# A change to a kernel

A Trainium2 kernel in raw Bass. Each change is traced through the code before it is run; then its result is given, and at the end why.

## The inputs

From the reference program:

~~~python
kernel_name = 'mk_xattn_ffn_d1_seqx_r8_6cf414'
~~~

The reference program's inputs, by name, type and shape:

~~~text
x: float32 [2, 512, 128]
ctx_1024: float32 [2, 77, 128]
L0_xattn_Wq: float32 [128, 128]
L0_xattn_bq: float32 [128]
L0_xattn_Wk: float32 [128, 128]
L0_xattn_bk: float32 [128]
L0_xattn_Wv: float32 [128, 128]
L0_xattn_bv: float32 [128]
L0_ffn_gate_w: float32 [128, 8]
L0_ffn_gate_b: float32 [8]
L0_ffn_w1: float32 [8, 128, 512]
L0_ffn_b1: float32 [8, 512]
L0_ffn_w2: float32 [8, 512, 128]
L0_ffn_b2: float32 [8, 128]
~~~

## The kernel

This version passes the check below. Parts that the changes do not touch are left out, as marked.

~~~python
from contextlib import ExitStack
import concourse.bass as bass
from concourse import mybir
F32 = mybir.dt.float32
BF16 = mybir.dt.bfloat16
F16 = mybir.dt.float16
U32 = mybir.dt.uint32
I32 = mybir.dt.int32
ALU = mybir.AluOpType
ACT = mybir.ActivationFunctionType
AX_X = mybir.AxisListType.X
P = 128
EPS = 1e-5
LOG_TINY = -87.33654
BIG = 4096.0
def xattn_moe_kernel(nc, x, ctx_in, Wq, bq, Wk, bk, Wv, bv, gate_w, gate_b, w1, b1, w2, b2, out):
    B, SQ, D = x.shape
    SKV = ctx_in.shape[1]
    E, _, H = w1.shape
    N = B * SQ
    I = SQ // P
    T = B * I
    S = E - 1
    J = S + T
    C = H // P
    SCALE = 1.0 / float(D) ** 0.5
    EXT = D + E
    ROW = EXT + 2
    RING = 8
    NB2 = E * D // P
    LOG_I, LOG_T, LOG_SQ = (n.bit_length() - 1 for n in (I, T, SQ))
    assert D == P and H == C * P and SKV <= P and B == 2 and E == 8 and T == S + 1
    assert (I, T, SQ) == (1 << LOG_I, 1 << LOG_T, 1 << LOG_SQ)
    rows_dram = nc.dram_tensor("token_rows", [N, ROW], F32).ap()
    b2_dram = nc.dram_tensor("b2_parts", [3, E * D], BF16).ap()
    with ExitStack() as ctx:
        def sb(name, shape, dt=F32):
            return ctx.enter_context(nc.sbuf_tensor(name, shape, dt))
        def sem(name):
            return ctx.enter_context(nc.semaphore(name))
        bank = [ctx.enter_context(nc.psum_tensor(f"bank{i}", [P, 512], F32)) for i in range(8)]
        x_sb = sb("x_sb", [P, B, I, EXT])
        ctx_sb = sb("ctx_sb", [SKV, B, D])
        wq_sb, wk_sb, wv_sb = sb("wq_sb", [P, D]), sb("wk_sb", [P, D]), sb("wv_sb", [P, D])
        bq_sb, bk_sb, bv_sb = sb("bq_sb", [P, 1]), sb("bk_sb", [P, 1]), sb("bv_sb", [1, D])
        bv_col = sb("bv_col", [P, 1])
        gw_sb, gb_sb = sb("gw_sb", [P, E]), sb("gb_sb", [P, E])
        w1_sb = sb("w1_sb", [P, S, H])
        w2_sb = sb("w2_sb", [P, S, C, D])
        b1_sb, b1T = sb("b1_sb", [E * C, P]), sb("b1T", [P, E, C])
        w1_more, w2_more = sb("w1_more", [P, T, H]), sb("w2_more", [P, T, C, D])
        b1_more, b2_more = sb("b1_more", [P, T, C]), sb("b2_more", [3, T, D], BF16)
        b2_sb = sb("b2_sb", [P, NB2])
        ident = sb("ident", [P, P])
        centre = sb("centre", [P, P])
        before = sb("before", [P, P], BF16)
        ones_bf = sb("ones_bf", [P, P], BF16)
# ... lines 58 to 73 left out
        stats, mv, varp, rstd = sb("stats", [P, T, 6]), sb("mv", [P, T, 2]), sb("varp", [P, T]), sb("rstd", [P, T])
        std = sb("std", [P, T])
        shift, mean_n = sb("shift", [P, T]), sb("mean_n", [P, T])
        xn, xT = sb("xn", [P, B, I, D]), sb("xT", [P, B, I, P])
        p_sb, pn_sb = sb("p_sb", [P, B, I, SKV]), sb("pn_sb", [P, B, I, SKV])
        smax, nsmax, ssum, sinv = (sb(n, [P, B, I]) for n in ("smax", "nsmax", "ssum", "sinv"))
        pT = sb("pT", [SKV, B, I, P])
# ... lines 81 to 103 left out
        emptyv = sb("emptyv", [P, J])
        row_int, part_p, part_b, part_i, part_pb = (sb(n, [P, J], I32) for n in ("row_int", "part_p", "part_b", "part_i", "part_pb"))
        part_ie = sb("part_ie", [P, J])
        part = sb("part", [P, 3, NB2], BF16)
        rest = sb("rest", [P, 2, NB2])
        b2_rows = sb("b2_rows", [3, E * D], BF16)
        gat = sb("gat", [P, J, ROW])
        xs, xsT = sb("xs", [P, 2, D]), sb("xsT", [P, 2, P])
        hT = sb("hT", [P, 2, C, P])
        y_sb = sb("y_sb", [P, J, D])
        x_loaded = [sem(f"x_loaded{b}") for b in range(B)]
        ctx_loaded, wq_loaded, wk_loaded, wv_loaded = (sem(n) for n in (
            "ctx_loaded", "wq_loaded", "wk_loaded", "wv_loaded"))
        bk_loaded, gate_loaded, experts_loaded, b1_loaded = (sem(n) for n in (
            "bk_loaded", "gate_loaded", "experts_loaded", "b1_loaded"))
        bq_loaded, gw_loaded, bv_col_loaded = sem("bq_loaded"), sem("gw_loaded"), sem("bv_col_loaded")
        b2_loaded, b2_stored, b2_ready = sem("b2_loaded"), sem("b2_stored"), sem("b2_ready")
        pool_chain, dve_chain = sem("pool_chain"), sem("dve_chain")
        ident_ready, consts_ready, centre_ready, ones_bf_ready, ones_row_ready, warm_ready = (sem(n) for n in (
            "ident_ready", "consts_ready", "centre_ready", "ones_bf_ready", "ones_row_ready", "warm_ready"))
# ... lines 124 to 128 left out
        act_xn_ready, dve_xn_ready, xT_ps, xT_ready = sem("act_xn_ready"), sem("dve_xn_ready"), sem("xT_ps"), sem("xT_ready")
        s_ps, max_ready, p_ready, pT_ps, pT_ready = (sem(n) for n in (
            "s_ps", "max_ready", "p_ready", "pT_ps", "pT_ready"))
        pn_ready, x1_ps, stats_ready = sem("pn_ready"), sem("x1_ps"), sem("stats_ready")
        xg_ready, x1_ready, zd_ready, ez_ready = (sem(n) for n in ("xg_ready", "x1_ready", "zd_ready", "ez_ready"))
        pick_ready, weight_ready, esum_ready = sem("pick_ready"), sem("weight_ready"), sem("esum_ready")
        lo_f_ready, away_ready, act_hot_ready = sem("lo_f_ready"), sem("away_ready"), sem("act_hot_ready")
        lo_ready, pool_hot_ready, means_ready = sem("lo_ready"), sem("pool_hot_ready"), sem("means_ready")
        chosen_ready, rank_ps, hot_ready, slot_ps = (sem(n) for n in (
            "chosen_ready", "rank_ps", "hot_ready", "slot_ps"))
        parts_ready, rows_ready, rows_stored = sem("parts_ready"), sem("rows_ready"), sem("rows_stored")
        src_ready, dst_ready, table_ready = sem("src_ready"), sem("dst_ready"), sem("table_ready")
        gathered = [sem(f"gathered{k}") for k in range(RING)]
        more_loaded = [sem(f"more_loaded{k}") for k in range(T)]
        late_stored = [sem(f"late_stored{j}") for j in range(T, J)]
        xs_ready, xsT_ps, xsT_ready, y_ps, y_ready, y_stored = (sem(n) for n in (
            "xs_ready", "xsT_ps", "xsT_ready", "y_ps", "y_ready", "y_stored"))
        act_h_ps, act_h_ready, dve_h_ps, dve_h_ready = (sem(n) for n in (
            "act_h_ps", "act_h_ready", "dve_h_ps", "dve_h_ready"))
        x_dram = x.rearrange("b (p i) d -> b p i d", i=I)
        rows_store = rows_dram.rearrange("(p t) c -> p t c", t=T)
        out_dram = out.rearrange("b s d -> (b s) d")
        s_bank, pT_bank, xT_bank = [bank[0], bank[1]], [bank[2], bank[3]], [bank[6], bank[7]]
        def s_tile(b, i, n=SKV + E):
            return s_bank[b][:, i * (SKV + E):i * (SKV + E) + n]
        def x1_tile(b, i):
            return bank[4 + 2 * b + i // 2][:, (i % 2) * EXT:(i % 2 + 1) * EXT]
        def w1_of(j, c):
            return (w1_sb[:, j] if j < S else w1_more[:, j - S])[:, c * P:(c + 1) * P]
        def w2_of(j, c):
            return w2_sb[:, j, c, :] if j < S else w2_more[:, j - S, c, :]
        def b1_of(j, c):
            return b1T[:, j + 1, c:c + 1] if j < S else b1_more[:, j - S, c:c + 1]
        def b2_of(j):
            return b2_rows[:, (j + 1) * D:(j + 2) * D] if j < S else b2_more[:, j - S, :]
        xsT_bank = [bank[6], bank[0]]
        act_h_bank, dve_h_bank = [bank[4], bank[2]], [bank[5], bank[3]]
        y_bank = [bank[7], bank[1]]
        HALF = C // 2
        ACT_XN = 1
        POOL_HOT, ACT_HOT = 3, 2
        WARM = [28, 9, 0, 14, 4, 2, 0, 50, 34, 34, 2]
        def is_a_tile(eng, tiles, j):
            return eng.If(tiles > j)
        block = ctx.enter_context(nc.Block())
        @block.sync
        def _(sp):
            sp.dma_start(x_sb[:, 0, :, 0:D], x_dram[0]).then_inc(x_loaded[0], 16)
            sp.dma_start(ctx_sb[:, :, :], ctx_in.rearrange("b s d -> s b d")).then_inc(ctx_loaded, 16)
            sp.dma_start(wq_sb[:, :], Wq).then_inc(wq_loaded, 16)
            sp.dma_start(x_sb[:, 1, :, 0:D], x_dram[1]).then_inc(x_loaded[1], 16)
            sp.dma_start(bq_sb[:, :], bq.rearrange("(d a) -> d a", a=1)).then_inc(bq_loaded, 16)
            sp.dma_start(wv_sb[:, :], Wv).then_inc(wv_loaded, 16)
            sp.dma_start(bv_col[:, :], bv.rearrange("(d a) -> d a", a=1)).then_inc(bv_col_loaded, 16)
            sp.dma_start(bv_sb[:, :], bv.rearrange("(a d) -> a d", a=1)).then_inc(wv_loaded, 16)
            sp.dma_start(gb_sb[:, :], gate_b.rearrange("(a e) -> a e", a=1).to_broadcast([P, E])).then_inc(gate_loaded, 16)
            sp.dma_start(b2_sb[:, :], b2.rearrange("e d -> (e d)").rearrange("(p f) -> p f", p=P)).then_inc(b2_loaded, 16)
            sp.dma_start(b1_sb[:, :], b1.rearrange("e (c q) -> (e c) q", q=P)).then_inc(b1_loaded, 16)
            for lo_e, hi_e in ((1, E // 2), (E // 2, E)):
                sp.dma_start(w1_sb[:, lo_e - 1:hi_e - 1], w1[lo_e:hi_e].rearrange("e d h -> d e h")).then_inc(experts_loaded, 16)
                for e in range(lo_e, hi_e):
                    sp.dma_start(w2_sb[:, e - 1], w2[e].rearrange("(c p) d -> p c d", p=P)).then_inc(experts_loaded, 16)
            sp.wait_ge(parts_ready, 1)
            sp.dma_start(b2_dram.rearrange("j (p f) -> p j f", p=P), part[:, :, :]).then_inc(b2_stored, 16)
            sp.wait_ge(b2_stored, 16)
            sp.dma_start(b2_rows[:, :], b2_dram).then_inc(b2_ready, 16)
            for b in range(B):
                sp.wait_ge(x1_ready, 2 * (b + 1))
                sp.dma_start(rows_store[:, b * I:(b + 1) * I, 0:EXT], rows[:, b, :, 0:EXT]).then_inc(rows_stored, 16)
            sp.wait_ge(means_ready, B)
            sp.wait_ge(rows_ready, 1)
            sp.dma_start(rows_store[:, :, EXT:], rows[:, :, :, EXT:].rearrange("p b i c -> p (b i) c")).then_inc(rows_stored, 16)
            sp.wait_ge(table_ready, 1)
            tiles = sp.value_load(table[0:1, T:T + 1], min_val=T, max_val=J)
            def fetch_weights(k):
                e = sp.value_load(table[0:1, k:k + 1], min_val=0, max_val=E - 1)
                here = more_loaded[k]
                sp.dma_start(w1_more[:, k, :], w1[bass.ds(e, 1)].rearrange("e d h -> d (e h)")).then_inc(here, 16)
                sp.dma_start(w2_more[:, k], w2[bass.ds(e, 1)].rearrange("e (c p) d -> p (e c) d", p=P)).then_inc(here, 16)
                sp.dma_start(b1_more[:, k, :], b1T[:, bass.ds(e, 1), :].rearrange("p e c -> p (e c)")).then_inc(here, 16)
                sp.dma_start(b2_more[:, k, :], b2_dram.rearrange("j (e d) -> j e d", e=E)[:, bass.ds(e, 1)]
                             .rearrange("j e d -> j (e d)")).then_inc(here, 16)
            sp.wait_ge(gathered[1], 16)
            fetch_weights(0)
            with ExitStack() as more:
                for j in range(T, J):
                    more.enter_context(sp.If(tiles > j))
                    fetch_weights(j - S)
            sp.wait_ge(y_stored, 16 * T)
            with ExitStack() as more:
                for j in range(T, J):
                    more.enter_context(sp.If(tiles > j))
                    sp.wait_ge(late_stored[j - T], 16)
        @block.gpsimd
        def _(pool):
            made = [0]
            def step(ins):
                made[0] += 1
                ins.then_inc(pool_chain, 1)
# ... lines 228 to 242 left out
            def inverse_root(src, dst, b, at):
                pool.wait_ge(var_ready, at)
                t = slice(b * I, (b + 1) * I)
                pool.tensor_tensor(dst[:, t], src[:, t], half[:, :], ALU.pow).then_inc(rstd_ready, 1)
# ... lines 247 to 257 left out
                last = pool.iota(at, pattern=pattern, base=base, channel_multiplier=scale,
                                 allow_small_or_imprecise_dtypes=True)
            last.then_inc(consts_ready, 1)
            pool.wait_ge(b2_loaded, 16)
            step(pool.tensor_copy(part[:, 0], b2_sb[:, :]))
            pool.wait_ge(pool_chain, made[0])
            step(pool.tensor_tensor(rest[:, 0], b2_sb[:, :], part[:, 0], ALU.subtract))
            pool.wait_ge(pool_chain, made[0])
            step(pool.tensor_copy(part[:, 1], rest[:, 0]))
            pool.wait_ge(pool_chain, made[0])
            step(pool.tensor_tensor(rest[:, 1], rest[:, 0], part[:, 1], ALU.subtract))
            pool.wait_ge(pool_chain, made[0])
            pool.tensor_copy(part[:, 2], rest[:, 1]).then_inc(parts_ready, 1)
            for b in range(B):
                inverse_root(varp2, rstd2, b, B + b + 1)
            pool.wait_ge(weight_ready, 1)
            step(pool.tensor_tensor(weighted[:, :], weight[:, :], rstd2[:, :], ALU.mult))
            pool.wait_ge(pool_chain, made[0])
            pool.wait_ge(esum_ready, 1)
            pool.tensor_tensor(rows[:, :, :, EXT + 1], weighted[:, :].rearrange("p (b i) -> p b i", b=B),
                               inv_esum[:, :].rearrange("p (b i) -> p b i", b=B), ALU.mult).then_inc(rows_ready, 1)
            pool.wait_ge(lo_ready, 1)
            for t in range(T - POOL_HOT, T):
                ins = pool.tensor_scalar(lo_hot[:, t, :], lo_iota[:, :], lo[:, t:t + 1], None, ALU.is_equal)
            ins.then_inc(pool_hot_ready, 1)
            def gather(j):
                pool.indirect_dma_start(gat[:, j, :], None, rows_dram,
                                        bass.IndirectOffsetOnAxis(src_row[:, j:j + 1], 0)).then_inc(gathered[j % RING], 16)
            def scatter(j):
                pool.wait_ge(y_ready, j + 1)
                pool.indirect_dma_start(out_dram, bass.IndirectOffsetOnAxis(dst_row[:, j:j + 1], 0), y_sb[:, j, :], None,
                                        bounds_check=N - 1, oob_is_err=False).then_inc(
                                            y_stored if j < T else late_stored[j - T], 16)
# ... lines 291 to 297 left out
            def gather_ahead(j):
                pool.wait_ge(gathered[j % RING], 16 * (j // RING))
                gather(j)
# ... lines 301 to 313 left out
        def _(act):
            act.wait_ge(warm_ready, 1)
            act.activation(warm[:, :], warm[:, :], ACT.Exp)
            act.dma_start(wk_sb[:, :], Wk).then_inc(wk_loaded, 16)
            act.dma_start(bk_sb[:, :], bk.rearrange("(d a) -> d a", a=1)).then_inc(bk_loaded, 16)
            act.dma_start(gw_sb[:, :], gate_w).then_inc(gw_loaded, 16)
            act.wait_ge(ctxT_ps, 1)
            act.copy(ctxT[:, :, :], bank[0][:, 0:B * SKV].rearrange("p (b s) -> p b s", b=B)).then_inc(ctxT_ready, 1)
            act.wait_ge(kT_ps, 1)
            act.wait_ge(bk_loaded, 16)
            act.activation(kT[:, :, :], bank[2][:, 0:B * SKV].rearrange("p (b s) -> p b s", b=B), ACT.Identity,
                           bias=bk_sb[:, 0:1]).then_inc(kT_ready, 1)
            def normalize(b):
                act.wait_ge(x_loaded[b], 16)
                act.wait_ge(shift_ready, b + 1)
                for i in range(ACT_XN):
                    t = b * I + i
                    act.activation(xn[:, b, i], x_sb[:, b, i, 0:D], ACT.Identity, bias=shift[:, t:t + 1],
                                   scale=rstd[:, t:t + 1]).then_inc(act_xn_ready, 1)
            normalize(0)
            act.wait_ge(xT_ps, 1)
            act.copy(xT[:, 0], xT_bank[0][:, :].rearrange("p (i q) -> p i q", i=I)).then_inc(xT_ready, 1)
            act.wait_ge(sw_ps, 1)
            act.copy(score_w[:, :, 0:SKV], bank[3][:, 0:B * SKV].rearrange("p (b s) -> p b s", b=B)).then_inc(
                score_w_ready, 1)
            act.wait_ge(vT_ps, 1)
            act.wait_ge(bv_col_loaded, 16)
            act.activation(vT[:, :, :], bank[2][:, 0:B * SKV].rearrange("p (b s) -> p b s", b=B), ACT.Identity,
                           bias=bv_col[:, 0:1]).then_inc(vT_ready, 1)
            normalize(1)
            def exp_scores(b):
                act.wait_ge(max_ready, b + 1)
                for i in range(I):
                    act.activation(p_sb[:, b, i], s_tile(b, i, SKV), ACT.Exp, bias=nsmax[:, b, i:i + 1], scale=SCALE,
                                   accum_out=ssum[:, b, i:i + 1]).then_inc(p_ready, 1)
            exp_scores(0)
            exp_scores(1)
            act.wait_ge(pT_ps, 2)
            act.wait_ge(pT_ready, 1)
            act.copy(pT[:, 1], pT_bank[1][0:SKV, :].rearrange("p (i q) -> p i q", i=I)).then_inc(pT_ready, 1)
            for k in range(2 * B):
                act.wait_ge(stats_ready, k + 1)
# ... lines 356 to 367 left out
            def copy_xsT(j):
                act.wait_ge(xsT_ps, j + 1)
                act.copy(xsT[:, j % 2], xsT_bank[j % 2][:, 0:P]).then_inc(xsT_ready, 1)
            def relu_half(j):
                if j >= S:
                    act.wait_ge(more_loaded[j - S], 64)
                act.wait_ge(act_h_ps, j + 1)
                for c in range(HALF):
                    act.activation(hT[:, j % 2, c], act_h_bank[j % 2][:, c * P:(c + 1) * P], ACT.Relu,
                                   bias=b1_of(j, c)).then_inc(act_h_ready, 1)
            act.wait_ge(table_ready, 1)
            tiles = act.value_load(table[0:1, T:T + 1], min_val=T, max_val=J)
            def step_and_next(j):
                if j + 1 < T:
                    copy_xsT(j + 1)
                    relu_half(j)
                elif j + 1 < J:
                    with act.If(tiles > j + 1):
                        copy_xsT(j + 1)
                        relu_half(j)
                        step_and_next(j + 1)
                    with act.Else():
                        relu_half(j)
                else:
                    relu_half(j)
# ... lines 393 to 396 left out
        def _(dve):
            made = [0]
            def step(ins):
                made[0] += 1
                ins.then_inc(dve_chain, 1)
                return made[0]
            def settled(at=None):
                dve.wait_ge(dve_chain, made[0] if at is None else at)
            def over_e(a, n=E):
                return a.unsqueeze(2).to_broadcast([a.shape[0], a.shape[1], n])
            def over_t(a, n=T):
                return a.unsqueeze(1).to_broadcast([a.shape[0], n, a.shape[1]])
            def variance(src, b, stats, mv, varp):
                for i in range(I):
                    last = step(dve.bn_stats(stats[:, b * I + i, :], src(i)))
                for i in range(I):
                    settled(last - I + 1 + i)
                    step(dve.bn_aggr(mv[:, b * I + i, :], stats[:, b * I + i, :]))
                settled()
                t = slice(b * I, (b + 1) * I)
                dve.tensor_scalar(varp[:, t], mv[:, t, 1], EPS, None, ALU.add).then_inc(var_ready, 1)
            def row_shift(b):
                ts = slice(b * I, (b + 1) * I)
                dve.wait_ge(rstd_ready, b + 1)
                step(dve.tensor_tensor(mean_n[:, ts], mv[:, ts, 0], rstd[:, ts], ALU.mult))
                settled()
                dve.tensor_scalar(shift[:, ts], mean_n[:, ts], -1.0, 1.0, ALU.mult, ALU.add).then_inc(shift_ready, 1)
            def normalize(t):
                dve.tensor_scalar(xn[:, t // I, t % I], x_sb[:, t // I, t % I, 0:D], rstd[:, t:t + 1], shift[:, t:t + 1],
                                  ALU.mult, ALU.add).then_inc(dve_xn_ready, 1)
            dve.memset(warm[:, :], 0.0).then_inc(warm_ready, 1)
            dve.wait_ge(x_loaded[0], 16)
            variance(lambda i: x_sb[:, 0, i, 0:D], 0, stats, mv, varp)
            row_shift(0)
            dve.wait_ge(shift_ready, 1)
            for t in range(ACT_XN, I):
# ... lines 433 to 435 left out
            settled()
            dve.wait_ge(wqT_ps, 1)
            dve.tensor_scalar(wqT[:, :], bank[1][:, 0:P], bq_share[:, 0:1], None, ALU.add).then_inc(wqT_ready, 1)
            dve.wait_ge(gwc_ps, 1)
            dve.tensor_copy(score_w[:, :, SKV:], over_t(bank[4][:, 0:E], B)).then_inc(gwc_ready, 1)
            dve.wait_ge(x_loaded[1], 16)
            variance(lambda i: x_sb[:, 1, i, 0:D], 1, stats, mv, varp)
            row_shift(1)
            dve.wait_ge(shift_ready, 2)
            for t in range(I + ACT_XN, T):
                normalize(t)
            step(dve.tensor_tensor(std[:, :], varp[:, :], rstd[:, :], ALU.mult))
            def row_max(b):
                dve.wait_ge(s_ps, b + 1)
                step(dve.tensor_reduce(smax[:, b], s_bank[b][:, 0:I * (SKV + E)].rearrange(
                    "p (i s) -> p i s", i=I)[:, :, 0:SKV], AX_X, ALU.max))
                settled()
                dve.tensor_scalar(nsmax[:, b], smax[:, b], -SCALE, None, ALU.mult).then_inc(max_ready, 1)
            def softmax(b):
                dve.wait_ge(p_ready, I * (b + 1))
                step(dve.reciprocal(sinv[:, b], ssum[:, b]))
                dve.tensor_tensor(x_sb[:, b, :, D:], s_bank[b][:, 0:I * (SKV + E)].rearrange(
                    "p (i s) -> p i s", i=I)[:, :, SKV:], over_e(std[:, b * I:(b + 1) * I]), ALU.mult).then_inc(xg_ready, 1)
                settled()
                dve.tensor_tensor(pn_sb[:, b], p_sb[:, b], over_e(sinv[:, b], SKV), ALU.mult).then_inc(pn_ready, 1)
            row_max(0)
            dve.wait_ge(xT_ps, 2)
            dve.wait_ge(xT_ready, 1)
            dve.tensor_copy(xT[:, 1], xT_bank[1][:, :].rearrange("p (i q) -> p i q", i=I)).then_inc(xT_ready, 1)
            dve.wait_ge(v_ps, 1)
            dve.tensor_copy(v_sb[:, :, :], bank[3][0:SKV, 0:B * EXT].rearrange("p (b d) -> p b d", b=B))
            dve.tensor_copy(b1T[:, :, :], bank[3][:, B * EXT:B * EXT + E * C].rearrange("p (e c) -> p e c", c=C)).then_inc(v_ready, 1)
            softmax(0)
            row_max(1)
            dve.wait_ge(pT_ps, 1)
            dve.tensor_copy(pT[:, 0], pT_bank[0][0:SKV, :].rearrange("p (i q) -> p i q", i=I)).then_inc(pT_ready, 1)
            softmax(1)
            for b in range(B):
                for i in range(I):
# ... lines 475 to 477 left out
                    if i % 2 == 1:
                        ins.then_inc(stats_ready, 1)
                for i in range(I):
                    t = b * I + i
# ... lines 482 to 485 left out
                ts = slice(b * I, (b + 1) * I)
                dve.tensor_scalar(varp2[:, ts], mv2[:, ts, 1], EPS, None, ALU.add).then_inc(var_ready, 1)
                dve.tensor_copy(rows[:, b, :, EXT], mv2[:, ts, 0]).then_inc(means_ready, 1)
            dve.wait_ge(gate_loaded, 16)
# ... lines 490 to 578 left out
            settled()
            dve.tensor_tensor(dst_row[:, :], part_pb[:, :], part_ie[:, :], ALU.add).then_inc(dst_ready, 1)
            def scale_rows(j):
                dve.wait_ge(gathered[j % RING], 16 * (j // RING + 1))
                dve.tensor_scalar(xs[:, j % 2], gat[:, j, 0:D], gat[:, j, EXT:EXT + 1], gat[:, j, EXT + 1:EXT + 2], ALU.subtract,
                                  ALU.mult).then_inc(xs_ready, 1)
            def relu_half(j):
                if j >= S:
                    dve.wait_ge(more_loaded[j - S], 64)
                dve.wait_ge(dve_h_ps, j + 1)
                for c in range(HALF, C):
                    dve.tensor_scalar(hT[:, j % 2, c], dve_h_bank[j % 2][:, (c - HALF) * P:(c - HALF + 1) * P],
                                      b1_of(j, c), 0.0, ALU.add, ALU.max).then_inc(dve_h_ready, 1)
            def add_residual(j):
                dve.wait_ge(y_ps, j + 1)
                dve.tensor_tensor(y_sb[:, j, :], y_bank[j % 2][:, 0:D], gat[:, j, 0:D], ALU.add).then_inc(y_ready, 1)
            def step_and_next(j):
                if j + 1 < T:
                    scale_rows(j + 1)
                    relu_half(j)
                    if j:
                        add_residual(j - 1)
                elif j + 1 < J:
                    with dve.If(tiles > j + 1):
                        scale_rows(j + 1)
                        relu_half(j)
                        add_residual(j - 1)
                        step_and_next(j + 1)
                    with dve.Else():
                        finish(j)
                else:
                    finish(j)
            def finish(j):
                relu_half(j)
                add_residual(j - 1)
                add_residual(j)
            dve.wait_ge(table_ready, 1)
            tiles = dve.value_load(table[0:1, T:T + 1], min_val=T, max_val=J)
            scale_rows(0)
            for j in range(T):
                step_and_next(j)
        @block.tensor
        def _(pe):
            def keep_warm(n, to):
                for _ in range(n):
                    pe.matmul(to[:, 0:P], ones_bf[:, :], ones_bf[:, :], start=True, stop=True)
            pe.wait_ge(ones_bf_ready, 1)
            keep_warm(WARM[0], bank[7])
            pe.wait_ge(ident_ready, 1)
            pe.wait_ge(ctx_loaded, 16)
            for b in range(B):
                ins = pe.transpose(bank[0][:, b * SKV:(b + 1) * SKV], ctx_sb[:, b, :], ident[0:SKV, 0:SKV])
            ins.then_inc(ctxT_ps, 1)
            keep_warm(WARM[1], bank[7])
            pe.wait_ge(wk_loaded, 16)
# ... lines 634 to 641 left out
            def transpose_x(b):
                for i in range(I):
                    if i < ACT_XN:
                        pe.wait_ge(act_xn_ready, b * ACT_XN + i + 1)
                    else:
                        pe.wait_ge(dve_xn_ready, b * (I - ACT_XN) + i - ACT_XN + 1)
                    ins = pe.transpose(xT_bank[b][:, i * P:(i + 1) * P], xn[:, b, i], ident[:, :])
                ins.then_inc(xT_ps, 1)
            keep_warm(WARM[10], bank[7])
            transpose_x(0)
            pe.wait_ge(kT_ready, 1)
            pe.wait_ge(wqT_ready, 1)
            pe.matmul(bank[3][:, 0:B * SKV], wqT[:, :], kT[:, :, :].rearrange("p b s -> p (b s)"),
                      start=True, stop=True).then_inc(sw_ps, 1)
            def scores(b):
                pe.wait_ge(xT_ready, b + 1)
                for i in range(I):
                    ins = pe.matmul(s_tile(b, i), xT[:, b, i], score_w[:, b], start=True, stop=True)
                ins.then_inc(s_ps, 1)
            pe.wait_ge(wv_loaded, 32)
            pe.matmul(bank[2][:, 0:B * SKV], wv_sb[:, :], ctxT_all, start=True, stop=True).then_inc(vT_ps, 1)
            pe.wait_ge(gwc_ready, 1)
            pe.wait_ge(score_w_ready, 1)
            scores(0)
            pe.wait_ge(ones_row_ready, 1)
            for b in range(B):
                o = bank[3][0:SKV, b * EXT:b * EXT + D]
                pe.matmul(o, ctxT[:, b, :], wv_sb[:, :], start=True, stop=False)
# ... lines 670 to 673 left out
            for b in range(B):
                ins = pe.matmul(bank[3][0:SKV, b * EXT + D:(b + 1) * EXT], vT[:, b, :], score_w[:, b, SKV:],
                                start=True, stop=True)
            ins.then_inc(v_ps, 1)
            transpose_x(1)
            keep_warm(WARM[3], bank[6])
            scores(1)
            def transpose_p(b):
                pe.wait_ge(pn_ready, b + 1)
                for i in range(I):
                    ins = pe.transpose(pT_bank[b][0:SKV, i * P:(i + 1) * P], pn_sb[:, b, i], ident[:, :])
                ins.then_inc(pT_ps, 1)
            def add_x(b):
                pe.wait_ge(xg_ready, b + 1)
                for i in range(I):
                    pe.matmul(x1_tile(b, i), ident[:, :], x_sb[:, b, i, :], start=i % 2 == 0, stop=False,
                              skip_group_check=True)
            def attend(b):
                pe.wait_ge(pT_ready, b + 1)
                for i in range(I):
                    ins = pe.matmul(x1_tile(b, i), pT[:, b, i], v_sb[:, b], start=False, stop=True, skip_group_check=True)
                    if i % 2 == 1:
                        ins.then_inc(x1_ps, 1)
            keep_warm(WARM[4], xT_bank[0])
            transpose_p(0)
            add_x(0)
            pe.wait_ge(v_ready, 1)
            attend(0)
            keep_warm(WARM[5], bank[6])
            transpose_p(1)
            add_x(1)
            attend(1)
            keep_warm(WARM[7], bank[2])
            pe.wait_ge(consts_ready, 1)
# ... lines 708 to 715 left out
            pe.matmul(rank, before[:, :], chosen[:, :, :].rearrange("p t e -> p (t e)"), start=False, stop=True,
                      skip_group_check=True).then_inc(rank_ps, 1)
            keep_warm(WARM[8], bank[0])
            pe.wait_ge(hot_ready, 1)
            pe.wait_ge(pool_hot_ready, 1)
            pe.wait_ge(act_hot_ready, ACT_HOT)
            for t in range(T):
                ins = pe.matmul(bank[3][:, 0:2 * J], lo_hot[:, t, :], hit[:, t].rearrange("p a j -> p (a j)"),
                                start=t == 0, stop=t == T - 1)
            ins.then_inc(slot_ps, 1)
            def turn_x(j):
                pe.wait_ge(xs_ready, j + 1)
                pe.transpose(xsT_bank[j % 2][:, 0:P], xs[:, j % 2], ident[:, :]).then_inc(xsT_ps, 1)
            def layer1(j):
                if j >= S:
                    pe.wait_ge(more_loaded[j - S], 64)
                pe.wait_ge(xsT_ready, j + 1)
                for c in range(C):
                    to, at, done = ((act_h_bank, c, act_h_ps) if c < HALF else (dve_h_bank, c - HALF, dve_h_ps))
                    ins = pe.matmul(to[j % 2][:, at * P:(at + 1) * P], w1_of(j, c), xsT[:, j % 2], start=True, stop=True)
                    if c in (HALF - 1, C - 1):
                        ins.then_inc(done, 1)
            def layer2(j):
                if j >= 2:
                    pe.wait_ge(y_ready, j - 1)
                for c in range(C):
                    if c < HALF:
                        pe.wait_ge(act_h_ready, HALF * j + c + 1)
                    else:
                        pe.wait_ge(dve_h_ready, (C - HALF) * j + c - HALF + 1)
                    pe.matmul(y_bank[j % 2][:, 0:D], hT[:, j % 2, c], w2_of(j, c), start=c == 0, stop=False)
                pe.matmul(y_bank[j % 2][:, 0:D], ones_bf[0:3, :], b2_of(j), start=False, stop=True).then_inc(y_ps, 1)
            def step_and_next(j):
                layer1(j)
                if j + 1 < T:
                    turn_x(j + 1)
                    if j:
                        layer2(j - 1)
                elif j + 1 < J:
                    with pe.If(tiles > j + 1):
                        turn_x(j + 1)
                        layer2(j - 1)
                        step_and_next(j + 1)
                    with pe.Else():
                        layer2(j - 1)
                        layer2(j)
                else:
                    layer2(j - 1)
                    layer2(j)
            pe.wait_ge(b2_ready, 16)
            pe.wait_ge(experts_loaded, 16 * (2 + S))
            pe.wait_ge(table_ready, 1)
            tiles = pe.value_load(table[0:1, T:T + 1], min_val=T, max_val=J)
# ... lines 769 to 772 left out
_INS = ['x', 'ctx_1024', 'L0_xattn_Wq', 'L0_xattn_bq', 'L0_xattn_Wk', 'L0_xattn_bk', 'L0_xattn_Wv', 'L0_xattn_bv',
        'L0_ffn_gate_w', 'L0_ffn_gate_b', 'L0_ffn_w1', 'L0_ffn_b1', 'L0_ffn_w2', 'L0_ffn_b2']
def kernel(**inputs):
# ... lines 776 to 781 left out
    for name in _INS:
        a = _np.ascontiguousarray(inputs[name])
        arrays[f"in_{name}"] = a
        args.append(nc.dram_tensor(f"in_{name}", a.shape, _mybir.dt.from_np(a.dtype), kind="ExternalInput").ap())
    shape = inputs['x'].shape
    args.append(nc.dram_tensor("out_0", shape, _mybir.dt.float32, kind="ExternalOutput").ap())
# ... lines 788 to 791 left out
~~~

## The check

Each version is built for the chip and then run in the instruction-level simulator with its race detector on. The run must end, and the outputs must be finite and agree with the reference within bounds. A version can fail by a data race, a semaphore race, a deadlock, NaN or inf, wrong values, a read of memory that it has not written, or a refusal by the build. The simulator fills memory that was never written with NaN and refuses most reads of bytes that still belong to an earlier tile. The race detector takes semaphore waits and drains, with what follows from them, as order. Queue order serves between TensorE's matmuls and transposes, except in the row-tile case below; on another engine it does not order a compute instruction's write after an earlier compute instruction's read, whatever the distance. It also counts as data races, when nothing orders them, two engines on one PSUM bank and 32-partition quadrant, reads included; two matmuls from different row tiles of one tiling mode into one bank and quadrant; and two Pool instructions in which different Q7 cores both read or both write the same 16 partitions, the cores being counted from each operand's start partition. A wait on an engine's compute instruction covers its earlier compute instructions. Most reads of SBUF or PSUM bytes last written under another tensor's name are refused, padding included.

## Change 1, to the kernel above

~~~diff
--- before.py
+++ after.py
@@ -27,12 +27,10 @@
     EXT = D + E
     ROW = EXT + 2
     RING = 8
-    NB2 = E * D // P
     LOG_I, LOG_T, LOG_SQ = (n.bit_length() - 1 for n in (I, T, SQ))
     assert D == P and H == C * P and SKV <= P and B == 2 and E == 8 and T == S + 1
     assert (I, T, SQ) == (1 << LOG_I, 1 << LOG_T, 1 << LOG_SQ)
     rows_dram = nc.dram_tensor("token_rows", [N, ROW], F32).ap()
-    b2_dram = nc.dram_tensor("b2_parts", [3, E * D], BF16).ap()
     with ExitStack() as ctx:
         def sb(name, shape, dt=F32):
             return ctx.enter_context(nc.sbuf_tensor(name, shape, dt))
@@ -49,8 +47,7 @@
         w2_sb = sb("w2_sb", [P, S, C, D])
         b1_sb, b1T = sb("b1_sb", [E * C, P]), sb("b1T", [P, E, C])
         w1_more, w2_more = sb("w1_more", [P, T, H]), sb("w2_more", [P, T, C, D])
-        b1_more, b2_more = sb("b1_more", [P, T, C]), sb("b2_more", [3, T, D], BF16)
-        b2_sb = sb("b2_sb", [P, NB2])
+        b1_more, b2_more = sb("b1_more", [P, T, C]), sb("b2_more", [P, T, D])
         ident = sb("ident", [P, P])
         centre = sb("centre", [P, P])
         before = sb("before", [P, P], BF16)
@@ -104,12 +101,11 @@
         emptyv = sb("emptyv", [P, J])
         row_int, part_p, part_b, part_i, part_pb = (sb(n, [P, J], I32) for n in ("row_int", "part_p", "part_b", "part_i", "part_pb"))
         part_ie = sb("part_ie", [P, J])
-        part = sb("part", [P, 3, NB2], BF16)
-        rest = sb("rest", [P, 2, NB2])
-        b2_rows = sb("b2_rows", [3, E * D], BF16)
+        b2_wide = sb("b2_wide", [P, S, D])
         gat = sb("gat", [P, J, ROW])
         xs, xsT = sb("xs", [P, 2, D]), sb("xsT", [P, 2, P])
         hT = sb("hT", [P, 2, C, P])
+        xb2 = sb("xb2", [P, 2, D])
         y_sb = sb("y_sb", [P, J, D])
         x_loaded = [sem(f"x_loaded{b}") for b in range(B)]
         ctx_loaded, wq_loaded, wk_loaded, wv_loaded = (sem(n) for n in (
@@ -117,7 +113,7 @@
         bk_loaded, gate_loaded, experts_loaded, b1_loaded = (sem(n) for n in (
             "bk_loaded", "gate_loaded", "experts_loaded", "b1_loaded"))
         bq_loaded, gw_loaded, bv_col_loaded = sem("bq_loaded"), sem("gw_loaded"), sem("bv_col_loaded")
-        b2_loaded, b2_stored, b2_ready = sem("b2_loaded"), sem("b2_stored"), sem("b2_ready")
+        b2_loaded = sem("b2_loaded")
         pool_chain, dve_chain = sem("pool_chain"), sem("dve_chain")
         ident_ready, consts_ready, centre_ready, ones_bf_ready, ones_row_ready, warm_ready = (sem(n) for n in (
             "ident_ready", "consts_ready", "centre_ready", "ones_bf_ready", "ones_row_ready", "warm_ready"))
@@ -136,13 +132,14 @@
         lo_ready, pool_hot_ready, means_ready = sem("lo_ready"), sem("pool_hot_ready"), sem("means_ready")
         chosen_ready, rank_ps, hot_ready, slot_ps = (sem(n) for n in (
             "chosen_ready", "rank_ps", "hot_ready", "slot_ps"))
-        parts_ready, rows_ready, rows_stored = sem("parts_ready"), sem("rows_ready"), sem("rows_stored")
+        rows_ready, rows_stored = sem("rows_ready"), sem("rows_stored")
         src_ready, dst_ready, table_ready = sem("src_ready"), sem("dst_ready"), sem("table_ready")
         gathered = [sem(f"gathered{k}") for k in range(RING)]
         more_loaded = [sem(f"more_loaded{k}") for k in range(T)]
         late_stored = [sem(f"late_stored{j}") for j in range(T, J)]
         xs_ready, xsT_ps, xsT_ready, y_ps, y_ready, y_stored = (sem(n) for n in (
             "xs_ready", "xsT_ps", "xsT_ready", "y_ps", "y_ready", "y_stored"))
+        xb2_ready = sem("xb2_ready")
         act_h_ps, act_h_ready, dve_h_ps, dve_h_ready = (sem(n) for n in (
             "act_h_ps", "act_h_ready", "dve_h_ps", "dve_h_ready"))
         x_dram = x.rearrange("b (p i) d -> b p i d", i=I)
@@ -160,38 +157,34 @@
         def b1_of(j, c):
             return b1T[:, j + 1, c:c + 1] if j < S else b1_more[:, j - S, c:c + 1]
         def b2_of(j):
-            return b2_rows[:, (j + 1) * D:(j + 2) * D] if j < S else b2_more[:, j - S, :]
+            return b2_wide[:, j, :] if j < S else b2_more[:, j - S, :]
         xsT_bank = [bank[6], bank[0]]
         act_h_bank, dve_h_bank = [bank[4], bank[2]], [bank[5], bank[3]]
         y_bank = [bank[7], bank[1]]
         HALF = C // 2
         ACT_XN = 1
         POOL_HOT, ACT_HOT = 3, 2
-        WARM = [28, 9, 0, 14, 4, 2, 0, 50, 34, 34, 2]
+        WARM = [28, 9, 0, 0, 8, 8, 0, 50, 34, 34, 2]
         def is_a_tile(eng, tiles, j):
             return eng.If(tiles > j)
         block = ctx.enter_context(nc.Block())
         @block.sync
         def _(sp):
             sp.dma_start(x_sb[:, 0, :, 0:D], x_dram[0]).then_inc(x_loaded[0], 16)
-            sp.dma_start(ctx_sb[:, :, :], ctx_in.rearrange("b s d -> s b d")).then_inc(ctx_loaded, 16)
-            sp.dma_start(wq_sb[:, :], Wq).then_inc(wq_loaded, 16)
             sp.dma_start(x_sb[:, 1, :, 0:D], x_dram[1]).then_inc(x_loaded[1], 16)
+            sp.dma_start(bk_sb[:, :], bk.rearrange("(d a) -> d a", a=1)).then_inc(bk_loaded, 16)
             sp.dma_start(bq_sb[:, :], bq.rearrange("(d a) -> d a", a=1)).then_inc(bq_loaded, 16)
-            sp.dma_start(wv_sb[:, :], Wv).then_inc(wv_loaded, 16)
+            sp.dma_start(gw_sb[:, :], gate_w).then_inc(gw_loaded, 16)
             sp.dma_start(bv_col[:, :], bv.rearrange("(d a) -> d a", a=1)).then_inc(bv_col_loaded, 16)
             sp.dma_start(bv_sb[:, :], bv.rearrange("(a d) -> a d", a=1)).then_inc(wv_loaded, 16)
             sp.dma_start(gb_sb[:, :], gate_b.rearrange("(a e) -> a e", a=1).to_broadcast([P, E])).then_inc(gate_loaded, 16)
-            sp.dma_start(b2_sb[:, :], b2.rearrange("e d -> (e d)").rearrange("(p f) -> p f", p=P)).then_inc(b2_loaded, 16)
             sp.dma_start(b1_sb[:, :], b1.rearrange("e (c q) -> (e c) q", q=P)).then_inc(b1_loaded, 16)
             for lo_e, hi_e in ((1, E // 2), (E // 2, E)):
                 sp.dma_start(w1_sb[:, lo_e - 1:hi_e - 1], w1[lo_e:hi_e].rearrange("e d h -> d e h")).then_inc(experts_loaded, 16)
                 for e in range(lo_e, hi_e):
                     sp.dma_start(w2_sb[:, e - 1], w2[e].rearrange("(c p) d -> p c d", p=P)).then_inc(experts_loaded, 16)
-            sp.wait_ge(parts_ready, 1)
-            sp.dma_start(b2_dram.rearrange("j (p f) -> p j f", p=P), part[:, :, :]).then_inc(b2_stored, 16)
-            sp.wait_ge(b2_stored, 16)
-            sp.dma_start(b2_rows[:, :], b2_dram).then_inc(b2_ready, 16)
+            sp.dma_start(b2_wide[:, :, :], b2[1:].rearrange("e d -> (e d)").rearrange("(a f) -> a f", a=1)
+                         .to_broadcast([P, S * D])).then_inc(b2_loaded, 16)
             for b in range(B):
                 sp.wait_ge(x1_ready, 2 * (b + 1))
                 sp.dma_start(rows_store[:, b * I:(b + 1) * I, 0:EXT], rows[:, b, :, 0:EXT]).then_inc(rows_stored, 16)
@@ -206,8 +199,7 @@
                 sp.dma_start(w1_more[:, k, :], w1[bass.ds(e, 1)].rearrange("e d h -> d (e h)")).then_inc(here, 16)
                 sp.dma_start(w2_more[:, k], w2[bass.ds(e, 1)].rearrange("e (c p) d -> p (e c) d", p=P)).then_inc(here, 16)
                 sp.dma_start(b1_more[:, k, :], b1T[:, bass.ds(e, 1), :].rearrange("p e c -> p (e c)")).then_inc(here, 16)
-                sp.dma_start(b2_more[:, k, :], b2_dram.rearrange("j (e d) -> j e d", e=E)[:, bass.ds(e, 1)]
-                             .rearrange("j e d -> j (e d)")).then_inc(here, 16)
+                sp.dma_start(b2_more[:, k, :], b2[bass.ds(e, 1)].to_broadcast([P, D])).then_inc(here, 16)
             sp.wait_ge(gathered[1], 16)
             fetch_weights(0)
             with ExitStack() as more:
@@ -258,16 +250,6 @@
                 last = pool.iota(at, pattern=pattern, base=base, channel_multiplier=scale,
                                  allow_small_or_imprecise_dtypes=True)
             last.then_inc(consts_ready, 1)
-            pool.wait_ge(b2_loaded, 16)
-            step(pool.tensor_copy(part[:, 0], b2_sb[:, :]))
-            pool.wait_ge(pool_chain, made[0])
-            step(pool.tensor_tensor(rest[:, 0], b2_sb[:, :], part[:, 0], ALU.subtract))
-            pool.wait_ge(pool_chain, made[0])
-            step(pool.tensor_copy(part[:, 1], rest[:, 0]))
-            pool.wait_ge(pool_chain, made[0])
-            step(pool.tensor_tensor(rest[:, 1], rest[:, 0], part[:, 1], ALU.subtract))
-            pool.wait_ge(pool_chain, made[0])
-            pool.tensor_copy(part[:, 2], rest[:, 1]).then_inc(parts_ready, 1)
             for b in range(B):
                 inverse_root(varp2, rstd2, b, B + b + 1)
             pool.wait_ge(weight_ready, 1)
@@ -314,9 +296,10 @@
         def _(act):
             act.wait_ge(warm_ready, 1)
             act.activation(warm[:, :], warm[:, :], ACT.Exp)
+            act.dma_start(ctx_sb[:, :, :], ctx_in.rearrange("b s d -> s b d")).then_inc(ctx_loaded, 16)
             act.dma_start(wk_sb[:, :], Wk).then_inc(wk_loaded, 16)
-            act.dma_start(bk_sb[:, :], bk.rearrange("(d a) -> d a", a=1)).then_inc(bk_loaded, 16)
-            act.dma_start(gw_sb[:, :], gate_w).then_inc(gw_loaded, 16)
+            act.dma_start(wq_sb[:, :], Wq).then_inc(wq_loaded, 16)
+            act.dma_start(wv_sb[:, :], Wv).then_inc(wv_loaded, 16)
             act.wait_ge(ctxT_ps, 1)
             act.copy(ctxT[:, :, :], bank[0][:, 0:B * SKV].rearrange("p (b s) -> p b s", b=B)).then_inc(ctxT_ready, 1)
             act.wait_ge(kT_ps, 1)
@@ -336,11 +319,13 @@
             act.wait_ge(sw_ps, 1)
             act.copy(score_w[:, :, 0:SKV], bank[3][:, 0:B * SKV].rearrange("p (b s) -> p b s", b=B)).then_inc(
                 score_w_ready, 1)
+            normalize(1)
             act.wait_ge(vT_ps, 1)
             act.wait_ge(bv_col_loaded, 16)
             act.activation(vT[:, :, :], bank[2][:, 0:B * SKV].rearrange("p (b s) -> p b s", b=B), ACT.Identity,
                            bias=bv_col[:, 0:1]).then_inc(vT_ready, 1)
-            normalize(1)
+            act.wait_ge(xT_ps, 2)
+            act.copy(xT[:, 1], xT_bank[1][:, :].rearrange("p (i q) -> p i q", i=I)).then_inc(xT_ready, 1)
             def exp_scores(b):
                 act.wait_ge(max_ready, b + 1)
                 for i in range(I):
@@ -348,8 +333,9 @@
                                    accum_out=ssum[:, b, i:i + 1]).then_inc(p_ready, 1)
             exp_scores(0)
             exp_scores(1)
+            act.wait_ge(pT_ps, 1)
+            act.copy(pT[:, 0], pT_bank[0][0:SKV, :].rearrange("p (i q) -> p i q", i=I)).then_inc(pT_ready, 1)
             act.wait_ge(pT_ps, 2)
-            act.wait_ge(pT_ready, 1)
             act.copy(pT[:, 1], pT_bank[1][0:SKV, :].rearrange("p (i q) -> p i q", i=I)).then_inc(pT_ready, 1)
             for k in range(2 * B):
                 act.wait_ge(stats_ready, k + 1)
@@ -425,8 +411,9 @@
                 dve.tensor_scalar(xn[:, t // I, t % I], x_sb[:, t // I, t % I, 0:D], rstd[:, t:t + 1], shift[:, t:t + 1],
                                   ALU.mult, ALU.add).then_inc(dve_xn_ready, 1)
             dve.memset(warm[:, :], 0.0).then_inc(warm_ready, 1)
-            dve.wait_ge(x_loaded[0], 16)
-            variance(lambda i: x_sb[:, 0, i, 0:D], 0, stats, mv, varp)
+            for b in range(B):
+                dve.wait_ge(x_loaded[b], 16)
+                variance(lambda i: x_sb[:, b, i, 0:D], b, stats, mv, varp)
             row_shift(0)
             dve.wait_ge(shift_ready, 1)
             for t in range(ACT_XN, I):
@@ -436,11 +423,9 @@
             settled()
             dve.wait_ge(wqT_ps, 1)
             dve.tensor_scalar(wqT[:, :], bank[1][:, 0:P], bq_share[:, 0:1], None, ALU.add).then_inc(wqT_ready, 1)
+            row_shift(1)
             dve.wait_ge(gwc_ps, 1)
             dve.tensor_copy(score_w[:, :, SKV:], over_t(bank[4][:, 0:E], B)).then_inc(gwc_ready, 1)
-            dve.wait_ge(x_loaded[1], 16)
-            variance(lambda i: x_sb[:, 1, i, 0:D], 1, stats, mv, varp)
-            row_shift(1)
             dve.wait_ge(shift_ready, 2)
             for t in range(I + ACT_XN, T):
                 normalize(t)
@@ -449,26 +434,21 @@
                 dve.wait_ge(s_ps, b + 1)
                 step(dve.tensor_reduce(smax[:, b], s_bank[b][:, 0:I * (SKV + E)].rearrange(
                     "p (i s) -> p i s", i=I)[:, :, 0:SKV], AX_X, ALU.max))
+                dve.tensor_tensor(x_sb[:, b, :, D:], s_bank[b][:, 0:I * (SKV + E)].rearrange(
+                    "p (i s) -> p i s", i=I)[:, :, SKV:], over_e(std[:, b * I:(b + 1) * I]), ALU.mult).then_inc(xg_ready, 1)
                 settled()
                 dve.tensor_scalar(nsmax[:, b], smax[:, b], -SCALE, None, ALU.mult).then_inc(max_ready, 1)
             def softmax(b):
                 dve.wait_ge(p_ready, I * (b + 1))
                 step(dve.reciprocal(sinv[:, b], ssum[:, b]))
-                dve.tensor_tensor(x_sb[:, b, :, D:], s_bank[b][:, 0:I * (SKV + E)].rearrange(
-                    "p (i s) -> p i s", i=I)[:, :, SKV:], over_e(std[:, b * I:(b + 1) * I]), ALU.mult).then_inc(xg_ready, 1)
                 settled()
                 dve.tensor_tensor(pn_sb[:, b], p_sb[:, b], over_e(sinv[:, b], SKV), ALU.mult).then_inc(pn_ready, 1)
             row_max(0)
-            dve.wait_ge(xT_ps, 2)
-            dve.wait_ge(xT_ready, 1)
-            dve.tensor_copy(xT[:, 1], xT_bank[1][:, :].rearrange("p (i q) -> p i q", i=I)).then_inc(xT_ready, 1)
+            row_max(1)
             dve.wait_ge(v_ps, 1)
             dve.tensor_copy(v_sb[:, :, :], bank[3][0:SKV, 0:B * EXT].rearrange("p (b d) -> p b d", b=B))
             dve.tensor_copy(b1T[:, :, :], bank[3][:, B * EXT:B * EXT + E * C].rearrange("p (e c) -> p e c", c=C)).then_inc(v_ready, 1)
             softmax(0)
-            row_max(1)
-            dve.wait_ge(pT_ps, 1)
-            dve.tensor_copy(pT[:, 0], pT_bank[0][0:SKV, :].rearrange("p (i q) -> p i q", i=I)).then_inc(pT_ready, 1)
             softmax(1)
             for b in range(B):
                 for i in range(I):
@@ -589,9 +569,13 @@
                 for c in range(HALF, C):
                     dve.tensor_scalar(hT[:, j % 2, c], dve_h_bank[j % 2][:, (c - HALF) * P:(c - HALF + 1) * P],
                                       b1_of(j, c), 0.0, ALU.add, ALU.max).then_inc(dve_h_ready, 1)
+                add_b2(j)
+            def add_b2(j):
+                dve.tensor_tensor(xb2[:, j % 2], gat[:, j, 0:D], b2_of(j), ALU.add).then_inc(xb2_ready, 1)
             def add_residual(j):
+                dve.wait_ge(xb2_ready, j + 1)
                 dve.wait_ge(y_ps, j + 1)
-                dve.tensor_tensor(y_sb[:, j, :], y_bank[j % 2][:, 0:D], gat[:, j, 0:D], ALU.add).then_inc(y_ready, 1)
+                dve.tensor_tensor(y_sb[:, j, :], y_bank[j % 2][:, 0:D], xb2[:, j % 2], ALU.add).then_inc(y_ready, 1)
             def step_and_next(j):
                 if j + 1 < T:
                     scale_rows(j + 1)
@@ -612,6 +596,7 @@
                 relu_half(j)
                 add_residual(j - 1)
                 add_residual(j)
+            dve.wait_ge(b2_loaded, 16)
             dve.wait_ge(table_ready, 1)
             tiles = dve.value_load(table[0:1, T:T + 1], min_val=T, max_val=J)
             scale_rows(0)
@@ -662,7 +647,9 @@
             pe.matmul(bank[2][:, 0:B * SKV], wv_sb[:, :], ctxT_all, start=True, stop=True).then_inc(vT_ps, 1)
             pe.wait_ge(gwc_ready, 1)
             pe.wait_ge(score_w_ready, 1)
+            transpose_x(1)
             scores(0)
+            scores(1)
             pe.wait_ge(ones_row_ready, 1)
             for b in range(B):
                 o = bank[3][0:SKV, b * EXT:b * EXT + D]
@@ -675,9 +662,6 @@
                 ins = pe.matmul(bank[3][0:SKV, b * EXT + D:(b + 1) * EXT], vT[:, b, :], score_w[:, b, SKV:],
                                 start=True, stop=True)
             ins.then_inc(v_ps, 1)
-            transpose_x(1)
-            keep_warm(WARM[3], bank[6])
-            scores(1)
             def transpose_p(b):
                 pe.wait_ge(pn_ready, b + 1)
                 for i in range(I):
@@ -694,14 +678,14 @@
                     ins = pe.matmul(x1_tile(b, i), pT[:, b, i], v_sb[:, b], start=False, stop=True, skip_group_check=True)
                     if i % 2 == 1:
                         ins.then_inc(x1_ps, 1)
-            keep_warm(WARM[4], xT_bank[0])
+            add_x(0)
+            add_x(1)
+            keep_warm(WARM[4], bank[2])
             transpose_p(0)
-            add_x(0)
+            keep_warm(WARM[5], bank[0])
+            transpose_p(1)
             pe.wait_ge(v_ready, 1)
             attend(0)
-            keep_warm(WARM[5], bank[6])
-            transpose_p(1)
-            add_x(1)
             attend(1)
             keep_warm(WARM[7], bank[2])
             pe.wait_ge(consts_ready, 1)
@@ -726,7 +710,7 @@
             def turn_x(j):
                 pe.wait_ge(xs_ready, j + 1)
                 pe.transpose(xsT_bank[j % 2][:, 0:P], xs[:, j % 2], ident[:, :]).then_inc(xsT_ps, 1)
-            def layer1(j):
+            def layer1(j, turn_next=True):
                 if j >= S:
                     pe.wait_ge(more_loaded[j - S], 64)
                 pe.wait_ge(xsT_ready, j + 1)
@@ -735,6 +719,8 @@
                     ins = pe.matmul(to[j % 2][:, at * P:(at + 1) * P], w1_of(j, c), xsT[:, j % 2], start=True, stop=True)
                     if c in (HALF - 1, C - 1):
                         ins.then_inc(done, 1)
+                    if c == HALF - 1 and turn_next:
+                        turn_x(j + 1)
             def layer2(j):
                 if j >= 2:
                     pe.wait_ge(y_ready, j - 1)
@@ -743,26 +729,26 @@
                         pe.wait_ge(act_h_ready, HALF * j + c + 1)
                     else:
                         pe.wait_ge(dve_h_ready, (C - HALF) * j + c - HALF + 1)
-                    pe.matmul(y_bank[j % 2][:, 0:D], hT[:, j % 2, c], w2_of(j, c), start=c == 0, stop=False)
-                pe.matmul(y_bank[j % 2][:, 0:D], ones_bf[0:3, :], b2_of(j), start=False, stop=True).then_inc(y_ps, 1)
+                    ins = pe.matmul(y_bank[j % 2][:, 0:D], hT[:, j % 2, c], w2_of(j, c), start=c == 0, stop=c == C - 1)
+                ins.then_inc(y_ps, 1)
             def step_and_next(j):
-                layer1(j)
                 if j + 1 < T:
-                    turn_x(j + 1)
+                    layer1(j)
                     if j:
                         layer2(j - 1)
                 elif j + 1 < J:
                     with pe.If(tiles > j + 1):
-                        turn_x(j + 1)
+                        layer1(j)
                         layer2(j - 1)
                         step_and_next(j + 1)
                     with pe.Else():
+                        layer1(j, turn_next=False)
                         layer2(j - 1)
                         layer2(j)
                 else:
+                    layer1(j, turn_next=False)
                     layer2(j - 1)
                     layer2(j)
-            pe.wait_ge(b2_ready, 16)
             pe.wait_ge(experts_loaded, 16 * (2 + S))
             pe.wait_ge(table_ready, 1)
             tiles = pe.value_load(table[0:1, T:T + 1], min_val=T, max_val=J)
~~~

### Trace

1. Hunks in order.
- b2 split tensors `b2_dram`, `part`, `rest`, `b2_rows`, `b2_sb` go. `b2_more` becomes `[P, T, D]` and `b2_wide [P, S, D]` and `xb2 [P, 2, D]` arrive.
- Semaphores `b2_stored`, `b2_ready`, `parts_ready` go and `xb2_ready` arrives.
- WARM counts change.
- Loads move between the SP and ACT queues, and b2 is broadcast to 128 partitions.
- Pool loses the split chain.
- ACT: `normalize(1)` precedes vT, and ACT copies `xT[:, 1]` and `pT[:, 0]`.
- DVE: both variances come first, `row_shift(1)` is earlier, the `xg` product moves from `softmax` into `row_max`, and `add_b2` is new.
- PE: `transpose_x(1)` and `scores(1)` are earlier, `add_x` comes before the p transposes, warm banks change, `turn_x(j+1)` moves inside `layer1`, and the b2 matmul goes.

2. Loads. `wv_loaded` gets 16 from ACT and 16 from SP, and PE waits for 32, so the count holds. `bk_loaded`, `gw_loaded`, `wq_loaded` and `ctx_loaded` each keep one DMA and a threshold of 16. `experts_loaded` still receives 2 w1 parts and 7 w2 loads, which is 16 * 9.

3. b2 broadcast. The destination `b2_wide[:, :, :]` is [128, 7, 128] and the source is [128, 896]: equal element counts and order, different rank. Whether the builder wants equal shapes is not shown, so no finding rests on it. DVE waits `b2_loaded, 16` before `scale_rows(0)`, so `b2_wide` is written before its first read. For j >= 7, `b2_more` is the fourth DMA on `more_loaded`, and `relu_half` waits for 64 before `add_b2`.

4. Removed Pool block. Its waits were on `b2_loaded` and its own chain. Later Pool steps wait on `made[0]`, which counts only issued steps, so the numbers agree.

5. Early DVE and ACT order. Could this deadlock? DVE does both variances, `row_shift(0)`, xn(0), wqT, `row_shift(1)`, gwc and xn(1). ACT does xn(0), xT(0), score_w, xn(1), vT and xT(1). PE issues vT before waiting for `gwc_ready` and `transpose_x(1)`, and `scores(1)` waits `xT_ready` 2, which ACT gives after vT. No printed cycle appears; the `gwc_ps` lines are left out.

6. The moved `xg` product. Does it see a finished `std`? The sequence on DVE is:
- `step(dve.tensor_tensor(std[:, :], varp[:, :], rstd[:, :], ALU.mult))`
- `row_max(0)`: `dve.wait_ge(s_ps, 1)`, then the `tensor_reduce`
- `dve.tensor_tensor(x_sb[:, 0, :, D:], ..., over_e(std[:, 0:I]), ALU.mult)`
- only then `settled()`.

Before the change the product stood in `softmax`, after `row_max`'s `settled()`, whose count included the std step. Now no `dve_chain` wait lies between the write and the first read.

7. Can `s_ps` order it instead? `s_ps` 1 comes from `scores(0)`. PE reaches that after `transpose_x(1)`, whose last DVE wait is on `dve_xn_ready` for the final `normalize(T-1)`. That normalize precedes the std step on DVE. A wait covers an instruction and the ones before it, not the one after it. `xT_ready` 1 and `gwc_ready` are earlier still. So the read of `std` is unordered after its write. The Trainium skill's Vector engine page says the pipeline DRAIN does not make a same-engine read-after-write safe and a semaphore is wanted. The same page says one intervening op removes the stale value on silicon, so the reduce may hide it in the values, but the race detector counts only waits and drains. This is a data race on `std` on every schedule. For b = 1, `row_max(0)`'s `settled()` has already passed, so that read is ordered.

8. PSUM banks around the softmax. The `xg` product reads bank 0 before `max_ready`, and ACT's exp waits `max_ready`, so those two reads do not meet. `add_x(1)` writes banks 6 and 7 after `xg_ready` 2, which follows `s_ps` 2 and so `xT_ready` 2: both xT copies are finished. `add_x(0)` writes bank 4 after `gwc_ready`. `keep_warm(WARM[5], bank[0])` follows `pn_ready` 1, which follows `p_ready` I, so exp(0) is finished with bank 0.

9. Bank 3. `transpose_p(1)` now stands before `pe.wait_ge(v_ready, 1)` and writes bank 3, which DVE reads for `v_sb` and `b1T`. It waits `pn_ready` 2, incremented by a DVE instruction issued after those copies, and the wait covers earlier ones. That is ordered. The vT wait before the warm writes to bank 2 is in left-out lines.

10. `turn_x` inside `layer1`. For j = 0, after c = HALF-1, PE waits `xs_ready` 2. DVE's `scale_rows(1)` precedes `relu_half(0)`, so it does not wait on this layer. ACT's `copy_xsT(1)` follows `xsT_ps` 2. At the end `turn_next=False` matches ACT and DVE, which have no further tile.

11. The two slots of `xb2`. `add_b2(j)` writes `xb2[:, j % 2]`, which `add_residual(j-2)` read in step j-1. In a middle step, j = 4, `relu_half(4)` waits `dve_h_ps` 5, incremented at c = C-1 after `turn_x(5)` waited `xs_ready` 6. `scale_rows(5)` follows `add_residual(2)` on DVE, so that write is ordered.

12. The last tile has no `turn_x`. With tiles = 8, `finish(7)` calls `relu_half(7)`, which waits `more_loaded[0]` and `dve_h_ps` 8. `layer1(7, turn_next=False)` depends on `xsT_ready` 8, hence `scale_rows(7)`, which DVE issued in step 6 before `add_residual(5)`. `layer2(5)`, earlier on PE, waits `y_ready` 4, `act_h_ready` 12 and `dve_h_ready` 12, and `layer2(6)` comes after `layer1(7)`. So nothing orders the write of `xb2[:, 1]` after `add_residual(5)` read it, and DVE queue order does not serve for a write after a read. Any larger tile count only moves this pair to its own last tile.

13. Weighing. Two unordered pairs stand: the read of `std` in `row_max(0)`, met first, and the write of `xb2` at the last tile. Both hold on every schedule. The values may well come out right, and the shape difference in the b2 load is only an unknown of the builder. The forecast is that the race detector reports a data race, with `std` first.

Verdict before the run: it fails with a data race (chance of passing: 5 in 100).

### Result

The version failed with a data race.

~~~text
RaceCondition: Single-core race (core 0)
READ(std) without proper synchronization with prior op WRITE(std) which is DVE instruction #33, but this READ is only synchronized with DVE instructions through #32.
Prior Instruction I-859 : DVE TensorTensor out=[dt.float32@std_set:[[8, 128], [1, 8]]] in=[dt.float32@varp_set:[[8, 128], [1, 8]], dt.float32@rstd_set:[[8, 128], [1, 8]]] op=AluOpType.mult  update:S[dve_chain]++1
Current Instruction I-862 : DVE TensorTensor out=[dt.float32@x_sb_set+128:[[1088, 128], [136, 4], [1, 8]]] in=[dt.float32@bank0_set+77:[[512, 128], [85, 4], [1, 8]], dt.float32@std_set:[[8, 128], [1, 4], [0, 8]]] op=AluOpType.mult  update:S[xg_ready]++1
~~~

## Trying a fix

Steps 6 and 7 found the reported pair: the `std` product is DVE write #33, while I-862 reads `std` synchronized only through #32. Moving `settled()` ahead of I-862 supplies the order and still covers `smax`. Steps 11 and 12 found the same slip in `xb2`, which `y_ready` at j - 1 closes.

~~~diff
--- before.py
+++ after.py
@@ -435,7 +435,7 @@
                 step(dve.tensor_reduce(smax[:, b], s_bank[b][:, 0:I * (SKV + E)].rearrange(
                     "p (i s) -> p i s", i=I)[:, :, 0:SKV], AX_X, ALU.max))
+                settled()
                 dve.tensor_tensor(x_sb[:, b, :, D:], s_bank[b][:, 0:I * (SKV + E)].rearrange(
                     "p (i s) -> p i s", i=I)[:, :, SKV:], over_e(std[:, b * I:(b + 1) * I]), ALU.mult).then_inc(xg_ready, 1)
-                settled()
                 dve.tensor_scalar(nsmax[:, b], smax[:, b], -SCALE, None, ALU.mult).then_inc(max_ready, 1)
             def softmax(b):
@@ -572,4 +572,6 @@
                 add_b2(j)
             def add_b2(j):
+                if j >= 2:
+                    dve.wait_ge(y_ready, j - 1)
                 dve.tensor_tensor(xb2[:, j % 2], gat[:, j, 0:D], b2_of(j), ALU.add).then_inc(xb2_ready, 1)
             def add_residual(j):
~~~

The moved `settled()` counts both the `std` step and the reduce, so both later reads are ordered. `add_residual(j - 2)` raises `y_ready` to j - 1 and is issued before `add_b2(j)` on every branch, so the new wait orders the slot reuse and cannot deadlock by itself. No count or space total changes. The remaining risk is a hidden fault in the reordered PSUM use or in left-out lines; the printed orders appear closed, so passing is likely. Chance of passing: 84 in 100.

The patched version passed the check.

The run passed: both `std` reads are ordered, and no second fault appeared; the patched version was not run on a chip. The patch cures. The `xb2` wait went in with the `std` hunks, so this run does not show it was needed alone. That pair is a write after a read, found in step 12, and not a read after a write as on `std`. The moved `settled()` also makes the gate product wait for the reduce, whose result it does not read; a wait for the `std` step's count alone would be narrower.

## Why change 1 failed

By the check's rule, DVE queue order does not order a read after a same-engine write; a wait or a drain must cover the write. Before the change, `row_max`'s `settled()` did so for the product in `softmax`.

On a chip, harm is unlikely: the Trainium skill's Vector engine page says one intervening DVE op removes the stale read, and the reduce intervenes. It also reports that AWS's compiler requires a semaphore there. This exact pair: not run on a chip.

The trace in hindsight. Steps 6 and 7 decided it, and both hold.

Step 3's doubt about the broadcast's differing ranks is settled: the patched version keeps that load and passes. Step 5 left the `gwc_ps` lines unread; the passing run met no deadlock there. Step 9 leaned on left-out lines for bank 2, yet printed lines order it: `scores(1)` waits `xT_ready` 2, and ACT's copy behind that count follows vT.

Step 12's second fault recounts correctly: `add_residual(5)` brings `y_ready` to 6, unawaited before `add_b2(7)`. The first run stopped earlier, so no run showed that fault. The patched version lacks it: `dve.wait_ge(y_ready, j - 1)` waits for 6 at j = 7.

To carry over. When an instruction moves across a `settled()` on the Vector engine, list every operand that wait covered, and check that some remaining wait or drain reaches each earlier access that conflicts with the moved instruction, not merely the instruction before that access.
